# A change to a kernel

A Trainium2 kernel in raw Bass. Each change is traced through the code before it is run; then its result is given, and at the end why.

## The inputs

From the reference program:

~~~python
kernel_name = 'mk_xattn_ffn_d1_seqx_r8_e0f634'
~~~

The reference program's inputs, by name, type and shape:

~~~text
x: float32 [128, 64, 128]
ctx_1024: float32 [128, 64, 128]
mask_BxS2_bf0: bool [128, 64]
L0_xattn_Wq: float32 [128, 1024]
L0_xattn_Wk: float32 [128, 1024]
L0_xattn_Wv: float32 [128, 1024]
L0_xattn_Wo: float32 [1024, 128]
L0_xattn_bo: float32 [128]
L0_ffn_w_gate: float32 [512, 128]
L0_ffn_w_up: float32 [512, 128]
L0_ffn_w_down: float32 [128, 512]
~~~

## The kernel

This version passes the check below. Parts that the changes do not touch are left out, as marked.

~~~python
import math
from contextlib import ExitStack
import numpy as np
import concourse.bass as bass
from concourse import mybir
F32 = mybir.dt.float32
F32R = mybir.dt.float32r
BF16 = mybir.dt.bfloat16
U8 = mybir.dt.uint8
ALU = mybir.AluOpType
ACT = mybir.ActivationFunctionType
AX = mybir.AxisListType.X
P = 128
FLT_MAX = float(np.finfo(np.float32).max)
ROUND = 1.5 * 2.0**23
EPS_LN = 1e-5
EPS_Q = 1e-5
QMAX = 127.0
def build(nc, x, ctx, mask, wq, wk, wv, wo, bo, w_gate, w_up, w_down, ident, causal, chooser, out):
    B, S, D = x.shape
    INNER = wq.shape[1]
    DH = 64
    H = INNER // DH
    HP = H // 2
    F = w_gate.shape[0]
    FB = F // P
    PAIRS = B * S // P
    GP = 4
    GROUPS = PAIRS // GP
    BODY = 2 * GP
    BODIES = PAIRS // BODY
    BANK = 512
    SCALE = DH ** -0.5
    assert D == P and 2 * S == P and H == 16 and PAIRS % BODY == 0 and F == BANK
    tok = lambda a: a.rearrange("b s d -> (b s) d").rearrange("(g q p) d -> g p q d", q=GP, p=P)
    x_g, ctx_g, out_g = tok(x), tok(ctx), tok(out)
    with ExitStack() as es:
        sb = lambda name, shape, dt=F32: es.enter_context(nc.sbuf_tensor(name, shape, dt))
        sem = lambda name: es.enter_context(nc.semaphore(name))
        ps = lambda name, n: es.enter_context(nc.psum_tensor(name, [P, n * BANK], F32))
        ps_s = ps("ps_s", 2)
        ps_kv = ps("ps_kv", 2)
        ps_a = ps("ps_a", 1)
        ps_b = ps("ps_b", 1)
        ps_g = ps("ps_g", 1)
        ps_u = ps("ps_u", 1)
        id_sb = sb("id_sb", [P, P])
        causal_sb = sb("causal_sb", [P, S])
        bo_sb = sb("bo_sb", [P, D])
        m_hi = sb("m_hi", [P, 2, HP, D], F32R)
        m_lo = sb("m_lo", [P, 2, HP, D], F32R)
        n_hi = sb("n_hi", [P, 2, HP, D], F32R)
        n_lo = sb("n_lo", [P, 2, HP, D], F32R)
        wg_t = sb("wg_t", [P, F], BF16)
        wu_t = sb("wu_t", [P, F], BF16)
        wd_t = sb("wd_t", [P, FB, D], BF16)
        ws = sb("ws", [P, 3])
        ws_rec = sb("ws_rec", [P, 3])
        ws_half = sb("ws_half", [P, 1])
        neg_half = sb("neg_half", [P, 1])
        neg_round = sb("neg_round", [P, 1])
        bias_sb = sb("bias_sb", [P, PAIRS, S])
        ctx_in = [sb(f"ctx_in{i}", [P, GP, D]) for i in range(2)]
        x_in = [sb(f"x_in{i}", [P, GP, D]) for i in range(2)]
# ... lines 65 to 69 left out
        kp = [sb(f"kp{i}", [P, H, GP * P]) for i in range(2)]
        x1 = [sb(f"x1_{i}", [P, GP, D]) for i in range(2)]
        vp = [sb(f"vp{i}", [P, 2, HP, D]) for i in range(2)]
        prob = [sb(f"prob{i}", [P, H, S]) for i in range(2)]
        prob_t = sb("prob_t", [P, HP, P])
        row_max = [sb(f"row_max{i}", [P, H]) for i in range(2)]
        row_sum = sb("row_sum", [P, H])
        row_rec = [sb(f"row_rec{i}", [P, H]) for i in range(2)]
        st1, mv1, ve1, rs1 = sb("st1", [P, 6]), sb("mv1", [P, 2]), sb("ve1", [P, 1]), sb("rs1", [P, 1])
        st2, mv2, ve2, rs2 = sb("st2", [P, 6]), sb("mv2", [P, 2]), sb("ve2", [P, 1]), sb("rs2", [P, 1])
        xn2 = sb("xn2", [P, D])
        xq = sb("xq", [P, D])
        xq_t = sb("xq_t", [P, P], BF16)
# ... lines 83 to 94 left out
        w_raw = [cut(0), cut(1), cut(2)]
        w_t = [cut(3 + i).rearrange("p (a d) -> p a d", d=D) for i in range(3)]
        wo_sb = cut(6).rearrange("p (a d) -> p a d", d=D)
        f_raw = kp[0][:, :, :].rearrange("p a b -> p (a b)")[:, 0:3 * F].rearrange("p (w f) -> p w f", w=3)
        tern = [hid, hid_q, gated]
        ones_sb = xn2
        f_sum = row_sum
# ... lines 102 to 106 left out
        wqkv_in, wo_in, ffn_in, id_in, mask_in, small_in, bo_in = (sem(n) for n in (
            "wqkv_in", "wo_in", "ffn_in", "id_in", "mask_in", "small_in", "bo_in"))
        ctx_loaded = [sem(f"ctx_loaded{i}") for i in range(2)]
        x_loaded = [sem(f"x_loaded{i}") for i in range(2)]
        xres_loaded = [sem(f"xres_loaded{i}") for i in range(2)]
        stored = [sem(f"stored{i}") for i in range(2)]
        const_set, absum_done, mean_ready, mean_done, tern_step = (sem(n) for n in (
            "const_set", "absum_done", "mean_ready", "mean_done", "tern_step"))
        wt_ready, wt_act, wt_dve, tern_t, tern_evac = (sem(n) for n in (
            "wt_ready", "wt_act", "wt_dve", "tern_t", "tern_evac"))
        m_ready, m_hi_done, m_lo_done, n_ready, n_hi_done, n_lo_done = (sem(n) for n in (
            "m_ready", "m_hi_done", "m_lo_done", "n_ready", "n_hi_done", "n_lo_done"))
        mask_step, maskrow_ready, bias_done = sem("mask_step"), sem("maskrow_ready"), sem("bias_done")
        ctxt_ready, xnt_ready, k_ready, v_ready, scores_ready = (sem(n) for n in (
            "ctxt_ready", "xnt_ready", "k_ready", "v_ready", "scores_ready"))
        pt_ready, attn_ready, xqt_ready, gate_ready, up_ready, ht_ready, down_ready = (sem(n) for n in (
            "pt_ready", "attn_ready", "xqt_ready", "gate_ready", "up_ready", "ht_ready", "down_ready"))
        ctxt_evac, xnt_evac, k_evac, v_evac, pt_evac, xqt_evac, ht_evac, exp_done, tanh_done = (sem(n) for n in (
            "ctxt_evac", "xnt_evac", "k_evac", "v_evac", "pt_evac", "xqt_evac", "ht_evac", "exp_done", "tanh_done"))
        ctlo_ready, biased, max_done, sum_step, ln1_step, xn_ready = (sem(n) for n in (
            "ctlo_ready", "biased", "max_done", "sum_step", "ln1_step", "xn_ready"))
        x1_done, ln2_step, xq_ready, h_step, hq_ready, x2_done = (sem(n) for n in (
            "x1_done", "ln2_step", "xq_ready", "h_step", "hq_ready", "x2_done"))
        shifted, normed, rstd1_done, rstd2_done, xres_ready = (sem(n) for n in (
            "shifted", "normed", "rstd1_done", "rstd2_done", "xres_ready"))
        LN1_STEPS, LN2_STEPS, H_STEPS = 3, 9, 7
        def live(it, c, back=0):
            return not isinstance(it, int) or 0 <= BODY * it + c - back < PAIRS
        def group_ahead(it, c, n):
            return not isinstance(it, int) or 2 * it + c // GP + n < GROUPS
        def slots(eng, slot, tail):
            for c in range(BODY):
                slot(0, c)
            with eng.Fori(1, BODIES - 1) as it:
                for c in range(BODY):
                    slot(it, c)
            for c in range(BODY + tail):
                slot(BODIES - 1, c)
        block = es.enter_context(nc.Block())
        @block.sync
        def _(sp):
            sp.dma_start(mask_u8.rearrange("b (p j) -> b p j", j=S),
                         mask.rearrange("(p b) j -> b p j", b=2)).then_inc(mask_in, 16)
            sp.dma_start(causal_sb[:], causal).then_inc(small_in, 16)
            sp.dma_start(choose_f[:], chooser).then_inc(small_in, 16)
            sp.dma_start(id_sb[:], ident).then_inc(id_in, 16)
            for w, dst in zip((wk, wq, wv), (w_raw[1], w_raw[0], w_raw[2])):
                sp.dma_start(dst, w).then_inc(wqkv_in, 16)
            for w, t in enumerate((w_gate, w_up)):
                sp.dma_start(f_raw[:, w, :].rearrange("p (a d) -> p a d", d=D),
                             t.rearrange("(a p) d -> p a d", p=P)).then_inc(ffn_in, 16)
            sp.dma_start(f_raw[:, 2, :], w_down).then_inc(ffn_in, 16)
            sp.dma_start(x_in[0][:], x_g[0]).then_inc(x_loaded[0], 16)
            sp.dma_start(ctx_in[0][:], ctx_g[0]).then_inc(ctx_loaded[0], 16)
            sp.dma_start(wo_sb, wo.rearrange("(a p) e -> p a e", p=P)).then_inc(wo_in, 16)
            sp.dma_start(bo_sb[:], bo.rearrange("(o d) -> o d", o=1).broadcast_to([P, D])).then_inc(bo_in, 16)
            sp.dma_start(x_in[1][:], x_g[1]).then_inc(x_loaded[1], 16)
            sp.dma_start(ctx_in[1][:], ctx_g[1]).then_inc(ctx_loaded[1], 16)
            sp.dma_start(x_res[0][:], x_g[0]).then_inc(xres_loaded[0], 16)
            def group(it, par):
                g = 2 * it + par
                dyn = lambda v, k: v[g + k] if isinstance(it, int) else v[bass.ds(g + k, 1)].rearrange(
# ... lines 169 to 193 left out
        def _(pe):
# ... lines 195 to 208 left out
                        t = nc.tensor.transpose(banks[2 * w + half][:, k * P:(k + 1) * P],
                                                w_raw[w][:, a * P:(a + 1) * P], id_sb[:])
                    t.then_inc(wt_ready, 1)
            pe.wait_ge(absum_done, 3)
            pe.wait_ge(const_set, 3)
            pe.wait_ge(bias_done, 8)
            mm(ps_g[:, 0:3], ones_sb[:], f_sum[:, 0:3], start=True, stop=True).then_inc(mean_ready, 1)
            pe.wait_ge(wt_act, 3)
            pe.wait_ge(wt_dve, 3)
            for par in range(2):
                r = slice(DH * par, DH * par + DH)
                for half in range(2):
# ... lines 221 to 225 left out
            def transpose_group(par):
                for src, dst, done in ((ctx_in, ps_b, ctxt_ready), (xn, ps_a, xnt_ready)):
                    for k in range(GP):
                        t = nc.tensor.transpose(dst[:, k * P:(k + 1) * P], src[par][:, k, :], id_sb[:])
                    t.then_inc(done, 1)
            def k_unit(h, par, dst):
                hi, lo = m_hi[:, h % 2, h // 2, :], m_lo[:, h % 2, h // 2, :]
                mm(dst, hi, ct_hi[par][:], start=True, stop=False)
                mm(dst, hi, ct_lo[par][:], start=False, stop=False)
                mm(dst, lo, ct_hi[par][:], start=False, stop=True).then_inc(k_ready, 1)
            pe.wait_ge(ctx_loaded[0], 16)
            pe.wait_ge(xn_ready, GP)
            transpose_group(0)
            pe.wait_ge(wo_in, 16)
            pe.wait_ge(mean_done, 1)
            for par in range(2):
                r = slice(DH * par, DH * par + DH)
                for half in range(2):
                    if par == 1:
                        pe.wait_ge(ctlo_ready, 1)
                        pe.wait_ge(xnt_evac, 1)
                    for k in range(4):
                        a = 4 * half + k
                        t = mm(banks[(6, 4)[par] + half][:, k * P:(k + 1) * P], w_t[2][r, a, :], wo_sb[r, a, :],
                               start=True, stop=True)
                    t.then_inc(n_ready, 1)
            for w, dst in enumerate((ps_g, ps_u, ps_g)):
                pe.wait_ge(tern_step, 3 * w + 3)
                if w < 2:
                    pe.wait_ge(n_lo_done, w + 1)
                else:
                    pe.wait_ge(tern_evac, 1)
                for k in range(4):
                    t = nc.tensor.transpose(dst[:, k * P:(k + 1) * P], tern[w][:, k * P:(k + 1) * P], id_sb[:])
                t.then_inc(tern_t, 1)
            pe.wait_ge(ctlo_ready, 1)
            pe.wait_ge(m_lo_done, 4)
            for h in range(H):
                if h >= 2:
                    pe.wait_ge(k_evac, h - 1)
                k_unit(h, 0, banks[2 + h % 2])
            pe.wait_ge(ctx_loaded[1], 16)
            pe.wait_ge(xn_ready, 2 * GP)
            pe.wait_ge(n_lo_done, 4)
            transpose_group(1)
            def slot(it, c):
                s = BODY * it + c
                g, q, par = 2 * it + c // GP, c % GP, c // GP % 2
                def v_and_k(u):
                    v_dst, k_dst = (banks[2], banks[3]) if u in (0, 3) else (banks[0], banks[1])
                    if live(it, c):
                        if u == 0 and live(it, c, 1):
                            pe.wait_ge(v_evac, 8 * s)
                        elif u == 1:
                            pe.wait_ge(biased, s + 1)
                        elif u:
                            pe.wait_ge(v_evac, 8 * s + (4, 2)[u == 3])
                        h2, half = u // 2, u % 2
                        hi, lo = (w[:, h2, 4 * half:4 * half + 4, :].rearrange("p a e -> p (a e)") for w in (n_hi, n_lo))
                        cols = slice(q * P, q * P + P)
                        mm(v_dst, ct_hi[par][:, cols], hi, start=True, stop=False)
                        mm(v_dst, ct_hi[par][:, cols], lo, start=False, stop=False)
                        mm(v_dst, ct_lo[par][:, cols], hi, start=False, stop=True).then_inc(v_ready, 1)
                    if live(it, c) and group_ahead(it, c, 1):
                        if u != 1:
                            pe.wait_ge(k_evac, 16 + 4 * s + (0, None, 2, 1)[u])
                        k_unit(4 * q + u, 1 - par, k_dst)
                if live(it, c):
                    if q == 0:
                        pe.wait_ge(k_evac, 16 * g + 16)
                        pe.wait_ge(xnt_evac, g + 1)
                    if live(it, c, 1):
                        pe.wait_ge(v_evac, 8 * s - 2)
                        if not isinstance(it, int) or group_ahead(it, c - 1, 1):
                            pe.wait_ge(k_evac, 16 + 4 * s - 1)
                    for half in range(2):
                        for b in range(2):
                            cols = slice(q * P + b * S, q * P + b * S + S)
                            t = mm(ps_s[b * S:(b + 1) * S, half * BANK:(half + 1) * BANK], xn_t[par][:, cols],
                                   kp[par][:, half * 8:half * 8 + 8, cols], start=True, stop=True)
                    t.then_inc(scores_ready, 1)
                if live(it, c) and q == 0 and group_ahead(it, c, 1):
                    pe.wait_ge(ctlo_ready, g + 2)
                    pe.wait_ge(xnt_evac, g + 2)
                if live(it, c, 3):
                    pe.wait_ge(hq_ready, s - 2)
                    for k in range(FB):
                        t = nc.tensor.transpose(ps_b[:, k * P:(k + 1) * P], hid_q[:, k * P:(k + 1) * P], id_sb[:])
                    t.then_inc(ht_ready, 1)
                if live(it, c, 2):
                    if live(it, c, 3):
                        pe.wait_ge(h_step, H_STEPS * (s - 3) + 2)
                    pe.wait_ge(xq_ready, s - 1)
                    nc.tensor.transpose(ps_u[:, 0:P], xq[:], id_sb[:]).then_inc(xqt_ready, 1)
                def prob_transposes(half, dst):
                    for k in range(4):
                        a = 4 * half + k
                        t = nc.tensor.transpose(
                            dst[:, k * P:(k + 1) * P],
                            prob[(c - 1) % 2][:, 2 * a:2 * a + 2, :].rearrange("p h j -> p (h j)"), id_sb[:])
                    t.then_inc(pt_ready, 1)
# ... lines 327 to 331 left out
                if live(it, c, 2):
                    pe.wait_ge(xqt_evac, s - 1)
                    mm(ps_g[:, :], xq_t[:], wg_t[:], start=True, stop=True).then_inc(gate_ready, 1)
                    mm(ps_u[:, :], xq_t[:], wu_t[:], start=True, stop=True).then_inc(up_ready, 1)
                if live(it, c, 1):
                    if live(it, c, 3):
                        pe.wait_ge(ht_evac, s - 2)
                    prob_transposes(1, ps_b)
                v_and_k(0)
                if live(it, c, 3):
                    pe.wait_ge(ht_evac, s - 2)
                    if live(it, c, 1):
                        pe.wait_ge(pt_evac, 2 * s - 1)
                    for k in range(FB):
                        t = mm(ps_a[:, D:2 * D], hid_t[:, k, :], wd_t[:, k, :], start=(k == 0), stop=(k == FB - 1))
                    t.then_inc(down_ready, 1)
                v_and_k(1)
                if live(it, c, 1):
                    pe.wait_ge(pt_evac, 2 * s)
                    pe.wait_ge(v_evac, 8 * s)
                    if live(it, c, 3):
# ... lines 353 to 355 left out
                            t = mm(ps_a[b * S:(b + 1) * S, 0:D], prob_t[:, a, b * S:(b + 1) * S],
                                   vp[(c - 1) % 2][:, b, a, :], start=(a == 0), stop=(a == HP - 1))
                    t.then_inc(attn_ready, 1)
                v_and_k(2)
                v_and_k(3)
                if live(it, c) and q == GP - 1 and group_ahead(it, c, 2):
                    pe.wait_ge(ctx_loaded[par], 16 * (it + 2))
                    pe.wait_ge(xn_ready, GP * g + 3 * GP)
                    pe.wait_ge(x1_done, s)
                    transpose_group(par)
            slots(pe, slot, 4 - 1)
        @block.scalar
        def _(act):
# ... lines 369 to 378 left out
            def take_group(par, g):
                act.wait_ge(ctxt_ready, g + 1)
                copy(ct_hi[par][:], ps_b[:, :]).then_inc(ctxt_evac, 1)
                act.wait_ge(xnt_ready, g + 1)
                copy(xn_t[par][:], ps_a[:, :]).then_inc(xnt_evac, 1)
            def take_k(par, h, n, bank):
                act.wait_ge(k_ready, n)
                copy(kp[par][:, h, :], banks[bank]).then_inc(k_evac, 1)
            take_group(0, 0)
            for k in range(4):
                act.wait_ge(n_ready, k + 1)
                copy(flat(n_hi[:, k // 2, 4 * (k % 2):4 * (k % 2) + 4, :]),
                     banks[(6, 7, 4, 5)[k]]).then_inc(n_hi_done, 1)
            for w, dst in enumerate((wg_t[:, :], wu_t[:, :], flat(wd_t[:, :, :]))):
                act.wait_ge(tern_t, w + 1)
                copy(dst, (ps_g, ps_u, ps_g)[w][:, :]).then_inc(tern_evac, 1)
            for h in range(H):
                take_k(0, h, h + 1, 2 + h % 2)
            take_group(1, 1)
            def slot(it, c):
                s = BODY * it + c
                g, q, par = 2 * it + c // GP, c % GP, c // GP % 2
                def take_v(u):
                    if live(it, c):
                        h2, half = u // 2, u % 2
                        act.wait_ge(v_ready, 4 * s + u + 1)
                        for b in range(2):
                            copy(flat(vp[c % 2][h2 * S:(h2 + 1) * S, b, 4 * half:4 * half + 4, :]),
                                 banks[(2, 0, 0, 2)[u]][b * S:(b + 1) * S, :]).then_inc(v_evac, 1)
                def take_k_quarter(u):
                    if live(it, c) and group_ahead(it, c, 1):
                        take_k(1 - par, 4 * q + u, 16 + 4 * s + u + 1, (3, 1, 1, 3)[u])
                if live(it, c, 3):
                    act.wait_ge(ht_ready, s - 2)
                    nc.scalar.activation(flat(hid_t[:, :, :]), ps_b[:, :], ACT.Identity,
                                         bias=neg_round[:]).then_inc(ht_evac, 1)
                if live(it, c, 2):
                    act.wait_ge(xqt_ready, s - 1)
                    nc.scalar.activation(xq_t[:], ps_u[:, 0:P], ACT.Identity, bias=neg_round[:]).then_inc(xqt_evac, 1)
                if live(it, c, 1):
                    for half, src in enumerate((ps_a, ps_b)):
                        act.wait_ge(pt_ready, 2 * s - 1 + half)
                        copy(flat(prob_t[:, 4 * half:4 * half + 4, :]), src[:, :]).then_inc(pt_evac, 1)
                if live(it, c, 2):
                    act.wait_ge(gate_ready, s - 1)
                    act.wait_ge(ln2_step, LN2_STEPS * (s - 1))
                    nc.scalar.activation(tanh_sb[:], ps_g[:, :], ACT.Tanh,
                                         scale=g_half[:, (c - 2) % 4:(c - 2) % 4 + 1]).then_inc(tanh_done, 1)
                take_v(0)
                take_k_quarter(0)
                if live(it, c):
                    act.wait_ge(shifted, s + 1)
                    nc.scalar.activation(prob[c % 2][:], prob[c % 2][:], ACT.Exp).then_inc(exp_done, 1)
                take_v(1)
                take_k_quarter(1)
                for u in (2, 3):
                    take_v(u)
                    take_k_quarter(u)
                if live(it, c) and q == GP - 1 and group_ahead(it, c, 2):
                    take_group(par, g + 2)
            slots(act, slot, 3)
        @block.vector
        def _(dve):
# ... lines 442 to 452 left out
            for k in range(8):
                dve.wait_ge(maskrow_ready, k + 1)
                n = BANK // S
                v.scalar_tensor_tensor(bias_sb[:, k * n:(k + 1) * n, :],
                                       banks[k].rearrange("p (n j) -> p n j", j=S), -FLT_MAX,
                                       causal_sb[:].rearrange("p (o j) -> p o j", o=1).broadcast_to([P, n, S]),
                                       ALU.mult, ALU.min).then_inc(bias_done, 1)
            for w in range(3):
                dve.wait_ge(wt_ready, 2 * w + 2)
                v.tensor_copy(flat(w_t[w][:, 4:8, :]), banks[2 * w + 1]).then_inc(wt_dve, 1)
            dve.wait_ge(ffn_in, 48)
            for w in range(3):
                v.tensor_reduce(f_sum[:, w:w + 1], f_raw[:, w, :], AX, ALU.add,
                                apply_absolute_value=True).then_inc(absum_done, 1)
            def ln1_stats(par, q, t, first):
                if first is not None:
                    dve.wait_ge(x_loaded[par], first)
                v.bn_stats(st1[:], x_in[par][:, q, :]).then_inc(ln1_step, 1)
            def ln1_aggregate(t):
                v.bn_aggr(mv1[:], st1[:]).then_inc(ln1_step, 1)
                dve.wait_ge(ln1_step, LN1_STEPS * t + 2)
                v.tensor_scalar(ve1[:], mv1[:, 1:2], EPS_LN, None, ALU.add).then_inc(ln1_step, 1)
            def ln1_apply(par, q, t):
                dve.wait_ge(rstd1_done, t + 1)
                v.tensor_scalar(xn[par][:, q, :], x_in[par][:, q, :], mv1[:, 0:1], rs1[:],
                                ALU.subtract, ALU.mult).then_inc(xn_ready, 1)
            def split_ctx(par, g):
                dve.wait_ge(ctxt_evac, g + 1)
                v.tensor_tensor(ct_lo[par][:], ps_b[:, :], ct_hi[par][:].bitcast(F32), ALU.subtract).then_inc(ctlo_ready, 1)
            def low_part(dst, src, hi, factor, done):
                v.scalar_tensor_tensor(flat(dst), src, factor, flat(hi).bitcast(F32),
                                       ALU.mult, ALU.subtract).then_inc(done, 1)
            for t in range(GP):
                ln1_stats(0, t, t, 16 if t == 0 else None)
                dve.wait_ge(ln1_step, LN1_STEPS * t + 1)
                ln1_aggregate(t)
                ln1_apply(0, t, t)
                dve.wait_ge(m_hi_done, t + 1)
                half = slice(4 * (t % 2), 4 * (t % 2) + 4)
                low_part(m_lo[:, t // 2, half, :], banks[t], m_hi[:, t // 2, half, :], SCALE, m_lo_done)
                if t == 0:
                    dve.wait_ge(mean_ready, 1)
                    v.tensor_scalar(ws[:], ps_g[:, 0:3], 1.0 / (F * D), EPS_Q, ALU.mult, ALU.max).then_inc(mean_done, 1)
                    dve.wait_ge(mean_done, 1)
                    v.reciprocal(ws_rec[:], ws[:]).then_inc(mean_done, 1)
                    v.tensor_scalar(ws_half[:], ws[:, 0:1], 0.5, None, ALU.mult).then_inc(mean_done, 1)
            split_ctx(0, 0)
            dve.wait_ge(mean_done, 3)
            for w in range(3):
                v.tensor_scalar(tern[w][:], f_raw[:, w, :], ws_rec[:, w:w + 1], ROUND,
                                ALU.mult, ALU.add).then_inc(tern_step, 1)
                dve.wait_ge(tern_step, 3 * w + 1)
                v.tensor_scalar(tern[w][:], tern[w][:], ROUND, 1.0, ALU.subtract, ALU.min).then_inc(tern_step, 1)
                dve.wait_ge(tern_step, 3 * w + 2)
                v.tensor_scalar(tern[w][:], tern[w][:], -1.0, None, ALU.max).then_inc(tern_step, 1)
            for k in range(4):
                dve.wait_ge(n_hi_done, k + 1)
                half = slice(4 * (k % 2), 4 * (k % 2) + 4)
                low_part(n_lo[:, k // 2, half, :], banks[(6, 7, 4, 5)[k]], n_hi[:, k // 2, half, :], 1.0, n_lo_done)
            for t in range(GP, 2 * GP):
                ln1_stats(1, t - GP, t, 16 if t == GP else None)
                dve.wait_ge(ln1_step, LN1_STEPS * t + 1)
                ln1_aggregate(t)
                ln1_apply(1, t - GP, t)
            def slot(it, c):
                s = BODY * it + c
                g, q, par = 2 * it + c // GP, c % GP, c // GP % 2
                if live(it, c) and q == 0 and group_ahead(it, c, 1):
                    split_ctx(1 - par, g + 1)
                if live(it, c):
                    dve.wait_ge(scores_ready, s + 1)
                    pair_bias = bias_sb[:, s:s + 1, :] if isinstance(it, int) else bias_sb[:, bass.ds(s, 1), :]
                    v.tensor_tensor(prob[c % 2][:], ps_s[:, :].rearrange("p (h j) -> p h j", j=S),
                                    pair_bias.broadcast_to([P, H, S]), ALU.add).then_inc(biased, 1)
                    dve.wait_ge(biased, s + 1)
                    v.tensor_reduce(row_max[c % 2][:], prob[c % 2][:], AX, ALU.max).then_inc(max_done, 1)
                ffn, ahead = live(it, c, 2), live(it, c) and group_ahead(it, c, 2)
                kf, f = (c - 2) % 4, H_STEPS * (s - 2)
                if ahead:
                    ln1_stats(par, q, s + BODY, 16 * (it + 2) if q == 0 else None)
                    dve.wait_ge(ln1_step, LN1_STEPS * (s + BODY) + 1)
                if ffn:
                    dve.wait_ge(tanh_done, s - 1)
# ... lines 536 to 560 left out
                if ffn:
                    dve.wait_ge(h_step, f + 6)
                    if live(it, c, 3):
                        dve.wait_ge(ht_ready, s - 2)
                    v.tensor_scalar(hid_q[:], hid[:], qs3[:], ROUND, ALU.mult, ALU.add).then_inc(hq_ready, 1)
                if live(it, c):
                    dve.wait_ge(exp_done, s + 1)
                    v.tensor_reduce(row_sum[:], prob[c % 2][:], AX, ALU.add).then_inc(sum_step, 1)
                    dve.wait_ge(sum_step, 2 * s + 1)
                    v.reciprocal(row_rec[c % 2][:], row_sum[:]).then_inc(sum_step, 1)
                if live(it, c, 1):
                    d = (c - 1) % BODY
                    kn, n = d % 4, LN2_STEPS * (s - 1)
# ... lines 574 to 588 left out
                if ffn:
                    v.tensor_scalar(o_scale[:, kf:kf + 1], clip3[:], ws[:, 2:3], 1.0 / QMAX,
                                    ALU.mult, ALU.mult).then_inc(h_step, 1)
                if live(it, c, 1):
                    v.bn_aggr(mv2[:], st2[:]).then_inc(ln2_step, 1)
                    dve.wait_ge(ln2_step, n + 2)
                    v.tensor_scalar(ve2[:], mv2[:, 1:2], EPS_LN, None, ALU.add).then_inc(ln2_step, 1)
                    dve.wait_ge(rstd2_done, s)
                    v.tensor_scalar(xn2[:], x1_d, mv2[:, 0:1], rs2[:], ALU.subtract, ALU.mult).then_inc(ln2_step, 1)
                    dve.wait_ge(ln2_step, n + 4)
                    v.tensor_reduce(amax2[:], xn2[:], AX, ALU.max, apply_absolute_value=True).then_inc(ln2_step, 1)
                    dve.wait_ge(ln2_step, n + 5)
                    v.tensor_scalar(clip2[:], amax2[:], EPS_Q, 1.0 / QMAX, ALU.max, ALU.mult).then_inc(ln2_step, 1)
                    dve.wait_ge(ln2_step, n + 6)
                    v.reciprocal(qs2[:], clip2[:]).then_inc(ln2_step, 1)
# ... lines 604 to 613 left out
        def _(pool):
            p = nc.gpsimd
            def rstd(dst, src, done):
                p.tensor_tensor(dst[:], src[:], neg_half[:], ALU.pow).then_inc(done, 1)
            def residual(par, g, loaded):
                pool.wait_ge(xres_loaded[par], loaded)
                p.tensor_tensor(x_res[par][:], x_res[par][:],
                                bo_sb[:].rearrange("p (o d) -> p o d", o=1).broadcast_to([P, GP, D]),
                                ALU.add).then_inc(xres_ready, 1)
# ... lines 623 to 627 left out
            def slot(it, c):
                s = BODY * it + c
                q, par = c % GP, c // GP % 2
                rows = lambda t: t[:].rearrange("p (h o) -> p h o", o=1).broadcast_to([P, H, S])
                if live(it, c) and q == 0:
                    residual(par, 2 * it + par, 16 * (it + 1))
                if live(it, c):
                    pool.wait_ge(max_done, s + 1)
                    p.tensor_tensor(prob[c % 2][:], prob[c % 2][:], rows(row_max[c % 2]),
                                    ALU.subtract).then_inc(shifted, 1)
                if live(it, c) and group_ahead(it, c, 2):
                    pool.wait_ge(ln1_step, LN1_STEPS * (s + BODY + 1))
                    rstd(rs1, ve1, rstd1_done)
                if live(it, c):
                    pool.wait_ge(sum_step, 2 * s + 2)
                    p.tensor_tensor(prob[c % 2][:], prob[c % 2][:], rows(row_rec[c % 2]),
                                    ALU.mult).then_inc(normed, 1)
                if live(it, c, 1):
                    pool.wait_ge(ln2_step, LN2_STEPS * (s - 1) + 3)
                    rstd(rs2, ve2, rstd2_done)
            slots(pool, slot, 3)
_INS = ["x", "ctx_1024", "mask_BxS2_bf0", "L0_xattn_Wq", "L0_xattn_Wk", "L0_xattn_Wv", "L0_xattn_Wo",
        "L0_xattn_bo", "L0_ffn_w_gate", "L0_ffn_w_up", "L0_ffn_w_down"]
def kernel(**inputs):
# ... lines 652 to 658 left out
    S = inputs["x"].shape[1]
# ... lines 660 to 663 left out
    for name, a in arrays.items():
        args.append(nc.dram_tensor(name, a.shape, mybir.dt.from_np(a.dtype), kind="ExternalInput").ap())
    out = nc.dram_tensor("out", inputs["x"].shape, F32, kind="ExternalOutput").ap()
# ... lines 667 to 670 left out
~~~

## The check

Each version is built for the chip and then run in the instruction-level simulator with its race detector on. The run must end, and the outputs must be finite and agree with the reference within bounds. A version can fail by a data race, a semaphore race, a deadlock, NaN or inf, wrong values, a read of memory that it has not written, or a refusal by the build. The simulator fills memory that was never written with NaN and refuses most reads of bytes that still belong to an earlier tile.

## Change 1, to the kernel above

~~~diff
--- before.py
+++ after.py
@@ -134,6 +134,8 @@
             return not isinstance(it, int) or 0 <= BODY * it + c - back < PAIRS
         def group_ahead(it, c, n):
             return not isinstance(it, int) or 2 * it + c // GP + n < GROUPS
+        def first(it, c):
+            return isinstance(it, int) and it == 0 and c == 0
         def slots(eng, slot, tail):
             for c in range(BODY):
                 slot(0, c)
@@ -209,12 +211,8 @@
                         t = nc.tensor.transpose(banks[2 * w + half][:, k * P:(k + 1) * P],
                                                 w_raw[w][:, a * P:(a + 1) * P], id_sb[:])
                     t.then_inc(wt_ready, 1)
-            pe.wait_ge(absum_done, 3)
-            pe.wait_ge(const_set, 3)
-            pe.wait_ge(bias_done, 8)
-            mm(ps_g[:, 0:3], ones_sb[:], f_sum[:, 0:3], start=True, stop=True).then_inc(mean_ready, 1)
-            pe.wait_ge(wt_act, 3)
-            pe.wait_ge(wt_dve, 3)
+            pe.wait_ge(wt_act, 2)
+            pe.wait_ge(wt_dve, 2)
             for par in range(2):
                 r = slice(DH * par, DH * par + DH)
                 for half in range(2):
@@ -235,44 +233,52 @@
                 mm(dst, lo, ct_hi[par][:], start=False, stop=True).then_inc(k_ready, 1)
             pe.wait_ge(ctx_loaded[0], 16)
             pe.wait_ge(xn_ready, GP)
+            pe.wait_ge(wt_act, 3)
+            pe.wait_ge(wt_dve, 3)
             transpose_group(0)
-            pe.wait_ge(wo_in, 16)
-            pe.wait_ge(mean_done, 1)
-            for par in range(2):
-                r = slice(DH * par, DH * par + DH)
-                for half in range(2):
-                    if par == 1:
-                        pe.wait_ge(ctlo_ready, 1)
-                        pe.wait_ge(xnt_evac, 1)
-                    for k in range(4):
-                        a = 4 * half + k
-                        t = mm(banks[(6, 4)[par] + half][:, k * P:(k + 1) * P], w_t[2][r, a, :], wo_sb[r, a, :],
-                               start=True, stop=True)
-                    t.then_inc(n_ready, 1)
-            for w, dst in enumerate((ps_g, ps_u, ps_g)):
-                pe.wait_ge(tern_step, 3 * w + 3)
-                if w < 2:
-                    pe.wait_ge(n_lo_done, w + 1)
-                else:
-                    pe.wait_ge(tern_evac, 1)
-                for k in range(4):
-                    t = nc.tensor.transpose(dst[:, k * P:(k + 1) * P], tern[w][:, k * P:(k + 1) * P], id_sb[:])
-                t.then_inc(tern_t, 1)
             pe.wait_ge(ctlo_ready, 1)
             pe.wait_ge(m_lo_done, 4)
+            pe.wait_ge(bias_done, 8)
             for h in range(H):
-                if h >= 2:
-                    pe.wait_ge(k_evac, h - 1)
-                k_unit(h, 0, banks[2 + h % 2])
-            pe.wait_ge(ctx_loaded[1], 16)
-            pe.wait_ge(xn_ready, 2 * GP)
-            pe.wait_ge(n_lo_done, 4)
-            transpose_group(1)
+                if h == H // 2:
+                    pe.wait_ge(absum_done, 3)
+                    pe.wait_ge(const_set, 3)
+                    mm(ps_s[:, 0:3], ones_sb[:], f_sum[:, 0:3], start=True, stop=True).then_inc(mean_ready, 1)
+                if h >= 4:
+                    pe.wait_ge(k_evac, h - 3)
+                k_unit(h, 0, banks[(2, 3, 6, 7)[h % 4]])
+            def rest_of_setup():
+                pe.wait_ge(wo_in, 16)
+                pe.wait_ge(k_evac, H)
+                for par in range(2):
+                    r = slice(DH * par, DH * par + DH)
+                    for half in range(2):
+                        if par == 1:
+                            pe.wait_ge(ctlo_ready, 1)
+                            pe.wait_ge(xnt_evac, 1)
+                        for k in range(4):
+                            a = 4 * half + k
+                            t = mm(banks[(6, 4)[par] + half][:, k * P:(k + 1) * P], w_t[2][r, a, :], wo_sb[r, a, :],
+                                   start=True, stop=True)
+                        t.then_inc(n_ready, 1)
+                for w, dst in enumerate((ps_g, ps_u, ps_g)):
+                    pe.wait_ge(tern_step, 3 * w + 3)
+                    if w < 2:
+                        pe.wait_ge(n_lo_done, w + 1)
+                    else:
+                        pe.wait_ge(tern_evac, 1)
+                    for k in range(4):
+                        t = nc.tensor.transpose(dst[:, k * P:(k + 1) * P], tern[w][:, k * P:(k + 1) * P], id_sb[:])
+                    t.then_inc(tern_t, 1)
+                pe.wait_ge(ctx_loaded[1], 16)
+                pe.wait_ge(xn_ready, 2 * GP)
+                pe.wait_ge(n_lo_done, 4)
+                transpose_group(1)
             def slot(it, c):
                 s = BODY * it + c
                 g, q, par = 2 * it + c // GP, c % GP, c // GP % 2
-                def v_and_k(u):
-                    v_dst, k_dst = (banks[2], banks[3]) if u in (0, 3) else (banks[0], banks[1])
+                def v_quarter(u):
+                    v_dst = banks[2] if u in (0, 3) else banks[0]
                     if live(it, c):
                         if u == 0 and live(it, c, 1):
                             pe.wait_ge(v_evac, 8 * s)
@@ -286,6 +292,8 @@
                         mm(v_dst, ct_hi[par][:, cols], hi, start=True, stop=False)
                         mm(v_dst, ct_hi[par][:, cols], lo, start=False, stop=False)
                         mm(v_dst, ct_lo[par][:, cols], hi, start=False, stop=True).then_inc(v_ready, 1)
+                def k_quarter(u):
+                    k_dst = banks[3] if u in (0, 3) else banks[1]
                     if live(it, c) and group_ahead(it, c, 1):
                         if u != 1:
                             pe.wait_ge(k_evac, 16 + 4 * s + (0, None, 2, 1)[u])
@@ -294,6 +302,8 @@
                     if q == 0:
                         pe.wait_ge(k_evac, 16 * g + 16)
                         pe.wait_ge(xnt_evac, g + 1)
+                    if first(it, c):
+                        pe.wait_ge(mean_done, 1)
                     if live(it, c, 1):
                         pe.wait_ge(v_evac, 8 * s - 2)
                         if not isinstance(it, int) or group_ahead(it, c - 1, 1):
@@ -304,6 +314,13 @@
                             t = mm(ps_s[b * S:(b + 1) * S, half * BANK:(half + 1) * BANK], xn_t[par][:, cols],
                                    kp[par][:, half * 8:half * 8 + 8, cols], start=True, stop=True)
                     t.then_inc(scores_ready, 1)
+                if first(it, c):
+                    rest_of_setup()
+                if live(it, c, 2):
+                    if live(it, c, 3):
+                        pe.wait_ge(h_step, H_STEPS * (s - 3) + 2)
+                    pe.wait_ge(xq_ready, s - 1)
+                    nc.tensor.transpose(ps_u[:, 0:P], xq[:], id_sb[:]).then_inc(xqt_ready, 1)
                 if live(it, c) and q == 0 and group_ahead(it, c, 1):
                     pe.wait_ge(ctlo_ready, g + 2)
                     pe.wait_ge(xnt_evac, g + 2)
@@ -312,11 +329,6 @@
                     for k in range(FB):
                         t = nc.tensor.transpose(ps_b[:, k * P:(k + 1) * P], hid_q[:, k * P:(k + 1) * P], id_sb[:])
                     t.then_inc(ht_ready, 1)
-                if live(it, c, 2):
-                    if live(it, c, 3):
-                        pe.wait_ge(h_step, H_STEPS * (s - 3) + 2)
-                    pe.wait_ge(xq_ready, s - 1)
-                    nc.tensor.transpose(ps_u[:, 0:P], xq[:], id_sb[:]).then_inc(xqt_ready, 1)
                 def prob_transposes(half, dst):
                     for k in range(4):
                         a = 4 * half + k
@@ -333,11 +345,12 @@
                     pe.wait_ge(xqt_evac, s - 1)
                     mm(ps_g[:, :], xq_t[:], wg_t[:], start=True, stop=True).then_inc(gate_ready, 1)
                     mm(ps_u[:, :], xq_t[:], wu_t[:], start=True, stop=True).then_inc(up_ready, 1)
+                v_quarter(0)
                 if live(it, c, 1):
                     if live(it, c, 3):
                         pe.wait_ge(ht_evac, s - 2)
                     prob_transposes(1, ps_b)
-                v_and_k(0)
+                k_quarter(0)
                 if live(it, c, 3):
                     pe.wait_ge(ht_evac, s - 2)
                     if live(it, c, 1):
@@ -345,7 +358,8 @@
                     for k in range(FB):
                         t = mm(ps_a[:, D:2 * D], hid_t[:, k, :], wd_t[:, k, :], start=(k == 0), stop=(k == FB - 1))
                     t.then_inc(down_ready, 1)
-                v_and_k(1)
+                v_quarter(1)
+                k_quarter(1)
                 if live(it, c, 1):
                     pe.wait_ge(pt_evac, 2 * s)
                     pe.wait_ge(v_evac, 8 * s)
@@ -356,8 +370,10 @@
                             t = mm(ps_a[b * S:(b + 1) * S, 0:D], prob_t[:, a, b * S:(b + 1) * S],
                                    vp[(c - 1) % 2][:, b, a, :], start=(a == 0), stop=(a == HP - 1))
                     t.then_inc(attn_ready, 1)
-                v_and_k(2)
-                v_and_k(3)
+                v_quarter(2)
+                k_quarter(2)
+                k_quarter(3)
+                v_quarter(3)
                 if live(it, c) and q == GP - 1 and group_ahead(it, c, 2):
                     pe.wait_ge(ctx_loaded[par], 16 * (it + 2))
                     pe.wait_ge(xn_ready, GP * g + 3 * GP)
@@ -385,16 +401,21 @@
                 act.wait_ge(k_ready, n)
                 copy(kp[par][:, h, :], banks[bank]).then_inc(k_evac, 1)
             take_group(0, 0)
-            for k in range(4):
-                act.wait_ge(n_ready, k + 1)
-                copy(flat(n_hi[:, k // 2, 4 * (k % 2):4 * (k % 2) + 4, :]),
-                     banks[(6, 7, 4, 5)[k]]).then_inc(n_hi_done, 1)
-            for w, dst in enumerate((wg_t[:, :], wu_t[:, :], flat(wd_t[:, :, :]))):
-                act.wait_ge(tern_t, w + 1)
-                copy(dst, (ps_g, ps_u, ps_g)[w][:, :]).then_inc(tern_evac, 1)
             for h in range(H):
-                take_k(0, h, h + 1, 2 + h % 2)
-            take_group(1, 1)
+                take_k(0, h, h + 1, (2, 3, 6, 7)[h % 4])
+            def rest_of_setup():
+                for k in range(4):
+                    act.wait_ge(n_ready, k + 1)
+                    copy(flat(n_hi[:, k // 2, 4 * (k % 2):4 * (k % 2) + 4, :]),
+                         banks[(6, 7, 4, 5)[k]]).then_inc(n_hi_done, 1)
+                exponential(0, 0)
+                for w, dst in enumerate((wg_t[:, :], wu_t[:, :], flat(wd_t[:, :, :]))):
+                    act.wait_ge(tern_t, w + 1)
+                    copy(dst, (ps_g, ps_u, ps_g)[w][:, :]).then_inc(tern_evac, 1)
+                take_group(1, 1)
+            def exponential(s, c):
+                act.wait_ge(shifted, s + 1)
+                nc.scalar.activation(prob[c % 2][:], prob[c % 2][:], ACT.Exp).then_inc(exp_done, 1)
             def slot(it, c):
                 s = BODY * it + c
                 g, q, par = 2 * it + c // GP, c % GP, c // GP % 2
@@ -408,32 +429,36 @@
                 def take_k_quarter(u):
                     if live(it, c) and group_ahead(it, c, 1):
                         take_k(1 - par, 4 * q + u, 16 + 4 * s + u + 1, (3, 1, 1, 3)[u])
+                def take_probs(half, src):
+                    if live(it, c, 1):
+                        act.wait_ge(pt_ready, 2 * s - 1 + half)
+                        copy(flat(prob_t[:, 4 * half:4 * half + 4, :]), src[:, :]).then_inc(pt_evac, 1)
+                if first(it, c):
+                    rest_of_setup()
+                if live(it, c, 2):
+                    act.wait_ge(xqt_ready, s - 1)
+                    nc.scalar.activation(xq_t[:], ps_u[:, 0:P], ACT.Identity, bias=neg_round[:]).then_inc(xqt_evac, 1)
                 if live(it, c, 3):
                     act.wait_ge(ht_ready, s - 2)
                     nc.scalar.activation(flat(hid_t[:, :, :]), ps_b[:, :], ACT.Identity,
                                          bias=neg_round[:]).then_inc(ht_evac, 1)
-                if live(it, c, 2):
-                    act.wait_ge(xqt_ready, s - 1)
-                    nc.scalar.activation(xq_t[:], ps_u[:, 0:P], ACT.Identity, bias=neg_round[:]).then_inc(xqt_evac, 1)
-                if live(it, c, 1):
-                    for half, src in enumerate((ps_a, ps_b)):
-                        act.wait_ge(pt_ready, 2 * s - 1 + half)
-                        copy(flat(prob_t[:, 4 * half:4 * half + 4, :]), src[:, :]).then_inc(pt_evac, 1)
+                take_probs(0, ps_a)
                 if live(it, c, 2):
                     act.wait_ge(gate_ready, s - 1)
                     act.wait_ge(ln2_step, LN2_STEPS * (s - 1))
                     nc.scalar.activation(tanh_sb[:], ps_g[:, :], ACT.Tanh,
                                          scale=g_half[:, (c - 2) % 4:(c - 2) % 4 + 1]).then_inc(tanh_done, 1)
                 take_v(0)
+                take_probs(1, ps_b)
                 take_k_quarter(0)
-                if live(it, c):
-                    act.wait_ge(shifted, s + 1)
-                    nc.scalar.activation(prob[c % 2][:], prob[c % 2][:], ACT.Exp).then_inc(exp_done, 1)
+                if live(it, c) and not first(it, c):
+                    exponential(s, c)
                 take_v(1)
                 take_k_quarter(1)
-                for u in (2, 3):
-                    take_v(u)
-                    take_k_quarter(u)
+                take_v(2)
+                take_k_quarter(2)
+                take_k_quarter(3)
+                take_v(3)
                 if live(it, c) and q == GP - 1 and group_ahead(it, c, 2):
                     take_group(par, g + 2)
             slots(act, slot, 3)
@@ -460,10 +485,6 @@
             for w in range(3):
                 dve.wait_ge(wt_ready, 2 * w + 2)
                 v.tensor_copy(flat(w_t[w][:, 4:8, :]), banks[2 * w + 1]).then_inc(wt_dve, 1)
-            dve.wait_ge(ffn_in, 48)
-            for w in range(3):
-                v.tensor_reduce(f_sum[:, w:w + 1], f_raw[:, w, :], AX, ALU.add,
-                                apply_absolute_value=True).then_inc(absum_done, 1)
             def ln1_stats(par, q, t, first):
                 if first is not None:
                     dve.wait_ge(x_loaded[par], first)
@@ -482,21 +503,33 @@
             def low_part(dst, src, hi, factor, done):
                 v.scalar_tensor_tensor(flat(dst), src, factor, flat(hi).bitcast(F32),
                                        ALU.mult, ALU.subtract).then_inc(done, 1)
+            def m_low(k):
+                dve.wait_ge(m_hi_done, k + 1)
+                half = slice(4 * (k % 2), 4 * (k % 2) + 4)
+                low_part(m_lo[:, k // 2, half, :], banks[k], m_hi[:, k // 2, half, :], SCALE, m_lo_done)
             for t in range(GP):
                 ln1_stats(0, t, t, 16 if t == 0 else None)
                 dve.wait_ge(ln1_step, LN1_STEPS * t + 1)
                 ln1_aggregate(t)
+                if t:
+                    m_low(t - 1)
                 ln1_apply(0, t, t)
-                dve.wait_ge(m_hi_done, t + 1)
-                half = slice(4 * (t % 2), 4 * (t % 2) + 4)
-                low_part(m_lo[:, t // 2, half, :], banks[t], m_hi[:, t // 2, half, :], SCALE, m_lo_done)
-                if t == 0:
-                    dve.wait_ge(mean_ready, 1)
-                    v.tensor_scalar(ws[:], ps_g[:, 0:3], 1.0 / (F * D), EPS_Q, ALU.mult, ALU.max).then_inc(mean_done, 1)
-                    dve.wait_ge(mean_done, 1)
-                    v.reciprocal(ws_rec[:], ws[:]).then_inc(mean_done, 1)
-                    v.tensor_scalar(ws_half[:], ws[:, 0:1], 0.5, None, ALU.mult).then_inc(mean_done, 1)
+            m_low(3)
             split_ctx(0, 0)
+            dve.wait_ge(ffn_in, 48)
+            for w in range(3):
+                v.tensor_reduce(f_sum[:, w:w + 1], f_raw[:, w, :], AX, ALU.add,
+                                apply_absolute_value=True).then_inc(absum_done, 1)
+            for t in range(GP, 2 * GP):
+                ln1_stats(1, t - GP, t, 16 if t == GP else None)
+                dve.wait_ge(ln1_step, LN1_STEPS * t + 1)
+                ln1_aggregate(t)
+                ln1_apply(1, t - GP, t)
+            dve.wait_ge(mean_ready, 1)
+            v.tensor_scalar(ws[:], ps_s[:, 0:3], 1.0 / (F * D), EPS_Q, ALU.mult, ALU.max).then_inc(mean_done, 1)
+            dve.wait_ge(mean_done, 1)
+            v.reciprocal(ws_rec[:], ws[:]).then_inc(mean_done, 1)
+            v.tensor_scalar(ws_half[:], ws[:, 0:1], 0.5, None, ALU.mult).then_inc(mean_done, 1)
             dve.wait_ge(mean_done, 3)
             for w in range(3):
                 v.tensor_scalar(tern[w][:], f_raw[:, w, :], ws_rec[:, w:w + 1], ROUND,
@@ -505,19 +538,16 @@
                 v.tensor_scalar(tern[w][:], tern[w][:], ROUND, 1.0, ALU.subtract, ALU.min).then_inc(tern_step, 1)
                 dve.wait_ge(tern_step, 3 * w + 2)
                 v.tensor_scalar(tern[w][:], tern[w][:], -1.0, None, ALU.max).then_inc(tern_step, 1)
-            for k in range(4):
-                dve.wait_ge(n_hi_done, k + 1)
-                half = slice(4 * (k % 2), 4 * (k % 2) + 4)
-                low_part(n_lo[:, k // 2, half, :], banks[(6, 7, 4, 5)[k]], n_hi[:, k // 2, half, :], 1.0, n_lo_done)
-            for t in range(GP, 2 * GP):
-                ln1_stats(1, t - GP, t, 16 if t == GP else None)
-                dve.wait_ge(ln1_step, LN1_STEPS * t + 1)
-                ln1_aggregate(t)
-                ln1_apply(1, t - GP, t)
+            def rest_of_setup():
+                for k in range(4):
+                    dve.wait_ge(n_hi_done, k + 1)
+                    half = slice(4 * (k % 2), 4 * (k % 2) + 4)
+                    low_part(n_lo[:, k // 2, half, :], banks[(6, 7, 4, 5)[k]], n_hi[:, k // 2, half, :], 1.0, n_lo_done)
+                split_ctx(1, 1)
             def slot(it, c):
                 s = BODY * it + c
                 g, q, par = 2 * it + c // GP, c % GP, c // GP % 2
-                if live(it, c) and q == 0 and group_ahead(it, c, 1):
+                if live(it, c) and q == 0 and group_ahead(it, c, 1) and not first(it, c):
                     split_ctx(1 - par, g + 1)
                 if live(it, c):
                     dve.wait_ge(scores_ready, s + 1)
@@ -526,6 +556,8 @@
                                     pair_bias.broadcast_to([P, H, S]), ALU.add).then_inc(biased, 1)
                     dve.wait_ge(biased, s + 1)
                     v.tensor_reduce(row_max[c % 2][:], prob[c % 2][:], AX, ALU.max).then_inc(max_done, 1)
+                if first(it, c):
+                    rest_of_setup()
                 ffn, ahead = live(it, c, 2), live(it, c) and group_ahead(it, c, 2)
                 kf, f = (c - 2) % 4, H_STEPS * (s - 2)
                 if ahead:
@@ -563,11 +595,6 @@
                     if live(it, c, 3):
                         dve.wait_ge(ht_ready, s - 2)
                     v.tensor_scalar(hid_q[:], hid[:], qs3[:], ROUND, ALU.mult, ALU.add).then_inc(hq_ready, 1)
-                if live(it, c):
-                    dve.wait_ge(exp_done, s + 1)
-                    v.tensor_reduce(row_sum[:], prob[c % 2][:], AX, ALU.add).then_inc(sum_step, 1)
-                    dve.wait_ge(sum_step, 2 * s + 1)
-                    v.reciprocal(row_rec[c % 2][:], row_sum[:]).then_inc(sum_step, 1)
                 if live(it, c, 1):
                     d = (c - 1) % BODY
                     kn, n = d % 4, LN2_STEPS * (s - 1)
@@ -593,6 +620,12 @@
                     v.bn_aggr(mv2[:], st2[:]).then_inc(ln2_step, 1)
                     dve.wait_ge(ln2_step, n + 2)
                     v.tensor_scalar(ve2[:], mv2[:, 1:2], EPS_LN, None, ALU.add).then_inc(ln2_step, 1)
+                if live(it, c):
+                    dve.wait_ge(exp_done, s + 1)
+                    v.tensor_reduce(row_sum[:], prob[c % 2][:], AX, ALU.add).then_inc(sum_step, 1)
+                    dve.wait_ge(sum_step, 2 * s + 1)
+                    v.reciprocal(row_rec[c % 2][:], row_sum[:]).then_inc(sum_step, 1)
+                if live(it, c, 1):
                     dve.wait_ge(rstd2_done, s)
                     v.tensor_scalar(xn2[:], x1_d, mv2[:, 0:1], rs2[:], ALU.subtract, ALU.mult).then_inc(ln2_step, 1)
                     dve.wait_ge(ln2_step, n + 4)
@@ -638,13 +671,13 @@
                 if live(it, c) and group_ahead(it, c, 2):
                     pool.wait_ge(ln1_step, LN1_STEPS * (s + BODY + 1))
                     rstd(rs1, ve1, rstd1_done)
+                if live(it, c, 1):
+                    pool.wait_ge(ln2_step, LN2_STEPS * (s - 1) + 3)
+                    rstd(rs2, ve2, rstd2_done)
                 if live(it, c):
                     pool.wait_ge(sum_step, 2 * s + 2)
                     p.tensor_tensor(prob[c % 2][:], prob[c % 2][:], rows(row_rec[c % 2]),
                                     ALU.mult).then_inc(normed, 1)
-                if live(it, c, 1):
-                    pool.wait_ge(ln2_step, LN2_STEPS * (s - 1) + 3)
-                    rstd(rs2, ve2, rstd2_done)
             slots(pool, slot, 3)
 _INS = ["x", "ctx_1024", "mask_BxS2_bf0", "L0_xattn_Wq", "L0_xattn_Wk", "L0_xattn_Wv", "L0_xattn_Wo",
         "L0_xattn_bo", "L0_ffn_w_gate", "L0_ffn_w_up", "L0_ffn_w_down"]
~~~

### Trace

**1. The diff in order.**
- Adds `first(it, c)`, true only for slot(0,0).
- PE setup: drops the mean matmul on `ps_g` and its waits. The M products wait for `wt_act`/`wt_dve` 2, and the waits for 3 move before `transpose_group(0)`.
- PE: the K units for group 0 move ahead of the N products and ternary transposes, over banks 2, 3, 6, 7. The mean goes to `ps_s` at h == 8. The rest becomes `rest_of_setup()`, called after the slot(0,0) scores.
- PE slots: `v_and_k` is split, the `xq` transpose moves up, and quarter 3 swaps K and V.
- ACT: `take_k` for 16 heads comes before the N copies and weight copies. Exp of slot 0 sits inside `rest_of_setup`. Evacuations are reordered to match PE.
- DVE: the abs-sums move after `split_ctx(0, 0)`, and LN1 of group 1 before the mean. Low parts of N and `split_ctx(1, 1)` go into `rest_of_setup`. Row sums move after `ve2`.
- Pool: `rstd2` moves before the probability scaling.

**2. Cycle at setup?**
PE issues h = 0..7 after `ctlo_ready` 1, `m_lo_done` 4 and `bias_done` 8. At h = 8 it waits for `absum_done` 3. DVE reaches the sums after `split_ctx(0, 0)`, which needs `ctxt_evac` 1 from ACT's `take_group(0, 0)`. PE fed that with `transpose_group(0)`, after `xn_ready` 4, `wt_act` 3 and `wt_dve` 3. DVE issues the `wt_dve` copies before LN1. None of these waits points back to h = 8. `m_low(t - 1)` sits before `ln1_apply(t)` and waits for `m_hi_done` up to 3, fed by PE M products that do not need `xn_ready`. The ACT side of `m_hi_done` and Pool's setup `rstd` calls are left out. The printed waits form no cycle.

**3. Cycle at slot(0,0)?**
Scores wait for `k_evac` 16, `xnt_evac` 1 and `mean_done` 1. DVE then gives `biased` 1 and `max_done` 1, and enters its `rest_of_setup`, waiting for `n_hi_done`. PE gives `n_ready` 1..4, and ACT copies. Then ACT waits for `shifted` 1, which Pool gives after `max_done` 1 and `residual`. PE's ternary transposes need `tern_step` 3, 6, 9 (all issued by DVE before slot 0) and `n_lo_done`. ACT ends with `take_group(1, 1)`, fed by PE after `n_lo_done` 4, and DVE's `split_ctx(1, 1)` needs `ctxt_evac` 2. Each step is fed by an earlier one, so the chain completes.

**4. K bank reuse.**
h = 4 writes bank 2 again after `k_evac` 1, h = 5 bank 3 after 2, h = 15 bank 7 after 12. The evacuation of head h - 4 raises `k_evac` to h - 3, which is what is awaited. Banks 6 and 7 last held mask rows, covered by `bias_done` 8. The N products reuse 6 and 7 after `pe.wait_ge(k_evac, H)`. Closed.

**5. The mean in `ps_s`.**
`ps_s[:, 0:3]` is bank 0, last read in setup by `m_low(0)`, covered by `m_lo_done` 4. The first `mean_done` increment is the reader of `ps_s`, and the scores wait for `mean_done` 1 before overwriting bank 0. `f_sum` is `row_sum`, first rewritten after slot 0's `exp_done`. Closed.

**6. Where do the raw FFN weights live while K is written?**
`f_raw = kp[0][:, :, :].rearrange("p a b -> p (a b)")[:, 0:3 * F]`. `kp[0]` is `[P, 16, 512]` and F = 512, so `f_raw[:, 0, :]` is exactly `kp[0][:, 0, :]`, `f_raw[:, 1, :]` is head 1 and `f_raw[:, 2, :]` is head 2. The diff does not touch that definition.
Before the change, PE's first K unit followed `pe.wait_ge(tern_step, 9)` at w = 2, by which time DVE had finished reading all of `f_raw`. That order protected the alias.
Now ACT runs `copy(kp[par][:, h, :], banks[bank])` for h = 0 after only `k_ready` 1. PE's unit for h = 0 waits for `ctlo_ready` 1, `m_lo_done` 4 and `bias_done` 8. None involves a read of `f_raw`.

**7. Does anything hold that copy behind the DVE reads?**
DVE order is `split_ctx(0, 0)` (raises `ctlo_ready`), `dve.wait_ge(ffn_in, 48)`, then `v.tensor_reduce(f_sum[:, w:w + 1], f_raw[:, w, :], ...)` raising `absum_done`. PE waits for `absum_done` 3 only at h == 8. By then it has also waited for `k_evac` 4 at h = 7, so heads 0, 1, 2 and 3 have already been written. The write of head 0 and the reduction of `f_raw[:, 0, :]` both follow `ctlo_ready` 1, on different engines, with no semaphore between them in either direction. PE's wait cannot repair it, and ACT's `take_k` has no other wait. The three reductions pair with three copies this way.

**8. The DMA side.**
The loads into `f_raw` raise `ffn_in`. In the printed lines only DVE waits for `ffn_in`, now after `split_ctx(0, 0)`. The printed route to ACT's K copies does not include it. A left-out PE or ACT setup line might wait for it, so this second pair stays conditional. It does not affect step 7, since a DMA wait orders nothing against DVE's later reads.

**9. The later reads.**
`v.tensor_scalar(tern[w][:], f_raw[:, w, :], ws_rec...)` follows `mean_ready` 1. That matmul follows `k_evac` 4 on PE's queue. These reads are therefore ordered after the K copies of heads 0 to 2 and take K values, not weights. The FFN weights would be ternarised K, certainly wrong numbers. The ternary step only clamps finite data, so no NaN is implied.

**10. Other aliases.**
`w_t[2]` and `wo_sb` are now read by PE after slot 0's scores, while DVE writes `prob[0]`. Their base `cut` is in left-out lines, so overlap cannot be settled.

**11. Slot reorders.**
`k_quarter(3)` waits for `k_evac` 16 + 4s + 1, which frees bank 3 from quarter 0. `v_quarter(3)` waits for `v_evac` 8s + 2, which frees bank 2. ACT takes K 3 and then V 3 in the same order. Pool's `rstd2` waits for `ln2_step` n + 3, which DVE issues before the row sum. PE's `v_quarter(0)` before `prob_transposes(1, ps_b)` matches ACT's `take_v(0)` before `take_probs(1, ps_b)`. These close.

**12. Forecast.**
The unordered ACT write and DVE read of `kp[0]` heads 0 to 2 is present on every schedule and occurs in setup, before any output. The wrong ternary weights come from the same cause but would show only in the final comparison. The race detector should report first.

Verdict before the run: it fails with a data race (chance of passing: 3 in 100).

### Result

The version failed with a data race.

~~~text
RaceCondition: Single-core race (core 0)
WRITE(kp0) without proper synchronization with prior op READ(kp0) which is DVE instruction #38, but this WRITE is only synchronized with DVE instructions through #37.
Prior Instruction I-3763 : DVE TensorReduce wait:S[ffn_in]>=48 out=[dt.float32@row_sum_set:[[16, 128], [1, 1]]] in=[dt.float32@kp0_set:[[8192, 128], [1, 512]]] op=AluOpType.add axis=AxisListType.X apply_absolute_value=True  update:S[absum_done]++1
Current Instruction I-2640 : ACT Activation wait:S[k_ready]>=1 out=[dt.float32@kp0_set:[[8192, 128], [1, 512]]] in=[dt.float32@ps_kv_set:[[1024, 128], [1, 512]], 0, 1, 0] func=ActivationFunctionType.Copy  update:S[k_evac]++1
~~~

## Trying a fix

Step 6 (with steps 7 and 9) found this: ACT's `take_k` copy after `k_ready` 1 writes kp0 while DVE instruction #38, the reduction of `f_raw[:, 0, :]`, is unordered; ACT is synchronized only through #37. While `f_raw` stays in heads 0 to 2 of `kp[0]`, the repair must put those heads after the ternary reads too. Making them last needs no new storage.

~~~diff
--- before.py
+++ after.py
@@ -247,5 +247,7 @@
                 if h >= 4:
                     pe.wait_ge(k_evac, h - 3)
-                k_unit(h, 0, banks[(2, 3, 6, 7)[h % 4]])
+                if h == H - 3:
+                    pe.wait_ge(tern_step, 9)
+                k_unit((h + 3) % H, 0, banks[(2, 3, 6, 7)[h % 4]])
             def rest_of_setup():
                 pe.wait_ge(wo_in, 16)
@@ -403,5 +405,5 @@
             take_group(0, 0)
             for h in range(H):
-                take_k(0, h, h + 1, (2, 3, 6, 7)[h % 4])
+                take_k(0, (h + 3) % H, h + 1, (2, 3, 6, 7)[h % 4])
             def rest_of_setup():
                 for k in range(4):
~~~

Heads 3 to 15 go first and miss `f_raw`; heads 0 to 2 follow `tern_step` 9, hence `ffn_in` 48 and every DVE read. The mean is issued at h == 8, before the wait at h == 13, so no printed cycle arises. Bank and evacuation counts stay by position, and PE and ACT rotate alike. The remaining risk is a second fault: the delayed reads of `w_t[2]` and `wo_sb`, whose base is left out, or a moved slot. Chance of passing: 82 in 100.

The patched version passed the check.

The pass confirms that heads 0 to 2 now follow the `f_raw` reads; the patched version was not run on a chip. The patch cures the fault. `tern_step` 9 is slightly more than the seventh increment, which marks the last `f_raw` read. So the last three K units also wait for the two clamps after that read, which do not touch `f_raw`. The forecast's risk over `w_t[2]` and `wo_sb` rested on left-out lines.

## Why change 1 failed

The deciding rule is that engines are ordered only through semaphores, as the Trainium skill's "The Big Picture" states, so an alias is safe only if its owner's first write to the shared bytes is ordered after the borrower's last read of them. PE's old wait for `tern_step` 9 supplied that, passed on to ACT through `k_ready`. A chip would be harmed too (not run): the later ternary reads take K values as weights.

The trace in hindsight. The forecast was right. Step 6 decided it by placing `f_raw` in heads 0 to 2 of `kp[0]`, and step 7 by showing that the wait at h == 8 comes too late.

Step 9 named a second effect of the same alias, which the patched version removes by placing those K copies after the ternary reads. Step 8's DMA pair rested on left-out lines and the result does not name it; those copies now also follow `ffn_in` 48, through DVE and PE. Step 10's doubt over the `cut` buffers rested on left-out lines too; they are unchanged in the patched version, and its check found no conflict there. Steps 2, 3 and 11 found no cycle, which the pass bears out in the simulator.

To carry over. When setup work is reordered, list every buffer that borrows another's bytes (here `f_raw` in `kp[0]`) and check that the owner's first write to those bytes is still ordered after the borrower's last read of them, including where that order came only from a wait that used to stand in front of the moved work.
